# A change to a kernel

A Trainium2 kernel in raw Bass. Each change is traced through the code before it is run; then its result is given, and at the end why.

## The inputs

From the reference program:

~~~python
kernel_name = 'mk_xattn_ffn_d2_seqx_r4_22eaa5'
~~~

The reference program's inputs, by name, type and shape:

~~~text
x: float32 [4, 1024, 256]
ctx_1024: float32 [4, 77, 256]
mask_1x1xSxS2_fk1: float32 [1, 1, 1024, 77]
mask_Bx1xSxS2_bk1: bool [4, 1, 1024, 77]
L0_xattn_wq_w: float32 [256, 256]
L0_xattn_wq_b: float32 [256]
L0_xattn_wk_w: float32 [256, 256]
L0_xattn_wk_b: float32 [256]
L0_xattn_wv_w: float32 [256, 256]
L0_xattn_wv_b: float32 [256]
L0_xattn_wo_w: float32 [256, 256]
L0_xattn_wo_b: float32 [256]
L0_ffn_router: float32 [256, 8]
L0_ffn_experts_gate: float32 [8, 256, 128]
L0_ffn_experts_up: float32 [8, 256, 128]
L0_ffn_experts_down: float32 [8, 128, 256]
L0_ffn_shared_gate: float32 [256, 256]
L0_ffn_shared_up: float32 [256, 256]
L0_ffn_shared_down: float32 [256, 256]
L1_xattn_Wq: float32 [256, 256]
L1_xattn_bq: float32 [256]
L1_xattn_Wk: float32 [256, 256]
L1_xattn_bk: float32 [256]
L1_xattn_Wv: float32 [256, 256]
L1_xattn_bv: float32 [256]
L1_xattn_Wo: float32 [256, 256]
L1_xattn_bo: float32 [256]
L1_ffn_ln1_g: float32 [256]
L1_ffn_ln1_b: float32 [256]
L1_ffn_w1: float32 [1024, 256]
L1_ffn_b1: float32 [1024]
L1_ffn_ln2_g: float32 [1024]
L1_ffn_ln2_b: float32 [1024]
L1_ffn_w2: float32 [256, 1024]
L1_ffn_b2: float32 [256]
~~~

## The kernel

This version passes the check below. Parts that the changes do not touch are left out, as marked.

~~~python
from contextlib import ExitStack
import numpy as np
import concourse.bass as bass
from concourse import mybir
F32 = mybir.dt.float32
F32R = mybir.dt.float32r
BF16 = mybir.dt.bfloat16
U8 = mybir.dt.uint8
ALU = mybir.AluOpType
ACT = mybir.ActivationFunctionType
AX = mybir.AxisListType
P = 128
B, SQ, D = 4, 1024, 256
SK = 77
HEADS, DH = 16, 16
G = D // P
HG = HEADS // G
T = B * SQ // P
TB = SQ // P
CK = -(-HG * SK // P)
LASTK = HG * SK - (CK - 1) * P
QH = P // 4
PAIRS = HG // 2
ROWS_OF_HEADS = P // QH
HQ = HG // ROWS_OF_HEADS
NE, TOPK, DE, DS = 8, 2, 128, 256
CH = NE + DS // P
ST = 4
# ... lines 29 to 33 left out
TOKENS = T * P
REGION = TOKENS
HALF = GW // 2
NH = TOPK * TOKENS // HALF + NE
NQ = NH // 2
WC = 2 * G * D + 2 * D
# ... lines 40 to 59 left out
def count(eng, sem, n):
    if n > 0:
        eng.wait_ge(sem, n)
def lay_out_steps(step, lead, lag=0):
    for t in range(-lead, T + lag):
        step(t, t % 2, lambda k: 0 <= t + k < T)
def run_steps(eng, step, lead, lag=0):
    first, last = lag, T - lead
# ... lines 68 to 82 left out
def inverse_root(act, v, y, n, s_v, s_y):
# ... lines 84 to 86 left out
    act.activation(y, y, ACT.Exp, scale=-0.5).then_inc(s_y, 1)
def factors(dve, sb, tiles, v, y, n, s_y, s_f, to=("rs", "nm")):
# ... lines 89 to 108 left out
def keep_busy(pe, sb, bank, n):
    for _ in range(n):
        pe.matmul(bank[:, 0:P], sb["ident"][:], sb["ident"][:], start=True, stop=True, skip_group_check=True)
def norm_x(act, sb, t, done):
    act.activation(sb["ha"][:, t, :], sb["x"][:, t, :], ACT.Identity, scale=sb["rs_x"][:, t:t + 1],
                   bias=sb["nm_x"][:, t:t + 1]).then_inc(done, 1)
# ... lines 115 to 118 left out
def scale_x(pool, sb, t, step):
    pool.tensor_tensor(sb["ha"][:, t, :], sb["ha"][:, t, :], sb["g1"][:], ALU.mult).then_inc(step, 1)
def shift_x(pool, sb, t, n, step):
    pool.wait_ge(step, n)
    pool.tensor_tensor(sb["ha"][:, t, :], sb["ha"][:, t, :], sb["c1"][:], ALU.add).then_inc(step, 1)
# ... lines 124 to 132 left out
    tile = sb["ha"][:, t, :]
# ... lines 134 to 151 left out
def mixed_rows(dram, a, first, n):
    at = 1 + a * TOKENS + first * P
# ... lines 154 to 159 left out
def keys_phase(nc, dram, sb):
    with ExitStack() as ctx:
        sem = lambda n: taken(ctx, nc, sb, n + sb["tag"])
        sbt = lambda n, s, d=F32: ctx.enter_context(nc.sbuf_tensor(n + sb["tag"], s, d))
# ... lines 164 to 172 left out
        pst = lambda n, s: ctx.enter_context(nc.psum_tensor(n + sb["tag"], s, F32))
# ... lines 174 to 176 left out
        aw, bqkv, bo = sb["aw"][0], sb["bqkv"][0], sb["bo"][0]
# ... lines 178 to 182 left out
        def _(sp):
            sp.dma_start(sb["ctx"][:], drows(dram["ctx"])).then_inc(sb["att_in"][0], 16)
            sp.dma_start(sb["aw"][0][:], drows(dram["aw"][0])).then_inc(sb["att_in"][0], 16)
# ... lines 186 to 197 left out
        def _(pool):
            pool.memset(sb["ones"][:], 1.0).then_inc(s_c, 1)
            pool.memset(sb["hm8"][:], 1.0).then_inc(s_c, 1)
            pool.memset(sb["kmask"][:], 1.0).then_inc(s_c, 1)
            pool.memset(sb["ident"][:], 0.0).then_inc(s_c, 1)
            pool.memset(sb["lower"][:], 1.0).then_inc(s_c, 1)
            pool.wait_ge(s_c, 5)
            pool.affine_select(out=sb["hm8"][:], in_=sb["hm8"][:], compare_op=ALU.is_ge, fill=0.0,
                               base=0, pattern=[[-DH, HG]], channel_multiplier=1).then_inc(s_c, 1)
            pool.affine_select(out=sb["kmask"][:], in_=sb["kmask"][:], compare_op=ALU.is_ge, fill=0.0,
                               base=0, pattern=[[P, CK], [-SK, HG]], channel_multiplier=1).then_inc(s_c, 1)
            pool.wait_ge(s_c, 7)
            pool.affine_select(out=sb["hm8"][:], in_=sb["hm8"][:], compare_op=ALU.is_ge, fill=0.0,
                               base=DH - 1, pattern=[[DH, HG]], channel_multiplier=-1).then_inc(s_c, 1)
            pool.affine_select(out=sb["kmask"][:], in_=sb["kmask"][:], compare_op=ALU.is_ge, fill=0.0,
                               base=SK - 1, pattern=[[-P, CK], [SK, HG]], channel_multiplier=-1).then_inc(s_c, 1)
# ... lines 214 to 238 left out
        def _(act):
            for n in range(2):
                done = sb["att_in"][n]
                act.dma_start(sb["bqkv"][n][:], dram["bqkv"][n].rearrange("p (a g) -> p a g", g=G)).then_inc(done, 16)
                act.dma_start(sb["bo"][n][:], dram["bo"][n].broadcast_to([P, D])).then_inc(done, 16)
                if n == 0:
                    act.dma_start(sb["mask"][:], drows(dram["m0"])).then_inc(sb["m0_in"], 16)
            act.preload_act_table_set("natural_log_exp_and_others")
            arrived(act)
            for b in range(B):
# ... lines 249 to 253 left out
                act.activation(rep[b % 2][:, :, HG * SK:CK * P], sb["ctx"][:, :, 0:CK * P - HG * SK],
                               ACT.Copy).then_inc(s_rep, 1)
            inverse_root(act, vr[:], yr[:], 0, s_var, s_y)
        @block.vector
        def _(dve):
# ... lines 259 to 272 left out
            for k in range(G):
                last = dve.tensor_scalar(bvb[:, k, :], sb["ones"][:], bqkv[:, 2, k:k + 1], None, ALU.mult)
            last.then_inc(s_bvb, 1)
# ... lines 276 to 279 left out
            dve.tensor_scalar(sb["mask"][:], sb["mask"][:], NEG, None, ALU.mult).then_inc(s_m, 1)
# ... lines 281 to 283 left out
            for t in range(TB):
                last = dve.bn_stats(st[:, t, :], sb["x"][:, t, :])
            last.then_inc(s_bn, 1)
            values(2)
            dve.wait_ge(s_bn, 1)
            for t in range(TB):
                last = dve.bn_aggr(sb["mv"][:, t, :], st[:, t, :])
            last.then_inc(s_bn, 1)
# ... lines 292 to 296 left out
        def _(pe):
# ... lines 298 to 306 left out
            for b in range(B):
# ... lines 308 to 310 left out
                for c in range(CK):
                    h = first_pair(c) * QH
                    for k in range(G):
                        wv = aw[:, k, 2 * D:3 * D].rearrange("p (g w) -> p g w", g=G)[:, :, h:h + P // 2]
# ... lines 315 to 329 left out
def attention_phase(nc, dram, sb, layer):
    tag = sb["tag"]
    spent, sb["spent"] = sb["spent"] if layer else [], [] if layer else sb["spent"]
    with ExitStack() as ctx:
        sem = lambda n: taken(ctx, nc, sb, n + tag)
        sbt = lambda n, s, d=F32: ctx.enter_context(nc.sbuf_tensor(n + tag, s, d))
        pst = lambda n, s, d=F32: ctx.enter_context(nc.psum_tensor(n + tag, s, d))
        (early_st, early_mv, factor_step, powers_ok, gathered, padded, logged, refined, normed, xt_ps, xt_sb, q_ps, q_sb, scored, masked, maxed, shifted, exped, pt_ps, pt_sb,
         weighed, recips, o_norm, projected, biased, added, stated) = (sem(n) for n in (
             "early_st", "early_mv", "factor_step", "powers_ok", "gathered", "padded", "logged", "refined", "normed", "xt_ps", "xt_sb", "q_ps", "q_sb", "scored", "masked", "maxed", "shifted",
             "exped", "pt_ps", "pt_sb", "weighed", "recips", "o_norm", "projected", "biased", "added", "stated"))
# ... lines 341 to 344 left out
        NS = HG * SK
        QS = HQ * SK
        chunks = [(g, c) for g in range(G) for c in range(CK)]
        J = -(-len(chunks) // 4)
        pair = lambda n, s: [sbt(f"{n}{i}", s) for i in range(2)]
# ... lines 350 to 357 stand in the diff
            pt = [spare[:, i, :, :] for i in range(2)]
        else:
            pt = [buffer[:].rearrange("p (n w) -> p n w", w=P) for buffer in sb["rep"]]
        st = pair("st", [P, 6])
        pA = pst("pA", [P, 512])
        pO = pst("pO", [P, 512])
        pS = sb["pS"] if layer else pst("pS", [P, 4, 512])
        pT = pst("pT", [P, 2, 512])
        spare_half = lambda t: pT[:, (J * (t - 3) + J - 1) % 2, D:2 * D]
        joined = sem("joined")
        if layer == 1:
            s_m, s_abs, s_tot, s_q, s_clip, y_in = (sem(n) for n in (
# ... lines 370 to 372 left out
            rowsum, wsc, wabs = sbt("w_rowsum", [P, 4]), sbt("w_scale", [P, 2]), sbt("w_abs", [P, 2])
            halves = [slice(i * HID, (i + 1) * HID) for i in range(2)]
            yb = [sb["ha"][:, a * TB:(a + 1) * TB, :] for a in range(TOPK)]
            raw = [sb[n][:].rearrange("p k n -> p (k n)") for n in ("w1", "w2")]
            rounded = [sb[n][:].rearrange("p k n -> p (k n)") for n in ("q1", "q2")]
            ABS, TOTAL, ROWS = (4, 5, 6, 7), 8, (9, 11, 13, 15, 17, 19)
# ... lines 379 to 381 left out
        aw, bqkv, bo = sb["aw"][layer], sb["bqkv"][layer], sb["bo"][layer]
        X, K, V, sel, MV = sb["x"], sb["K"], sb["V"], sb["sel"], sb["mv"]
        batch = lambda b: slice(b * TB, (b + 1) * TB)
        four = lambda n: slice(n * ST, (n + 1) * ST)
        own_norm, moe_norm, mlp_norm = ("rs", "nm", "queries"), ("rs", "nm", "experts"), ("rs_x", "nm_x")
        if layer == 0:
            turns = [(batch(b), -1 if b == 1 else TB * (b - 1), own_norm) for b in range(1, B)]
            turns += [(batch(b), TB * (b + 1) + 3, moe_norm) for b in range(B - 1)]
# ... lines 390 to 409 left out
        def ahead(t):
# ... lines 411 to 413 left out
            if t in (-3, -1):
                return list(range(AHEAD, ST) if t == -3 else range(ST, TB))
            return [TB + t] if 0 <= t < T - TB else []
# ... lines 417 to 419 left out
        def _(sp):
            if layer == 0:
                rows = lambda ap: ap.rearrange("(k p) n -> p k n", p=P)
                sp.dma_start(sb["rt"][:], rows(dram["rt"])).then_inc(sb["moe_in"], 16)
                sp.dma_start(sb["aw"][1][:], rows(dram["aw"][1])).then_inc(sb["att_in"][1], 16)
# ... lines 425 to 427 left out
                for n in range(max(ZEROINGS, PIECES)):
# ... lines 429 to 432 left out
                    if n < ZEROINGS:
                        sp.wait_ge(added, n + 1)
                        sp.dma_start(dram["slots"][n * blocks * GW:(n + 1) * blocks * GW, :]
                                     .rearrange("(n p j) d -> p n (j d)", p=P, j=ST),
                                     sb["sx"][0][:].rearrange("p (a j) d -> p a (j d)", a=1).broadcast_to([P, blocks, ST * ROW])
                                     ).then_inc(sb["zeroed"], 16)
                sp.wait_ge(sb["zeroed"], 16 * ZEROINGS)
            else:
                rows = lambda ap: ap.rearrange("(k p) n -> p k n", p=P)
                for a in range(TOPK):
                    sp.dma_start(yb[a], mixed_rows(dram, a, TB, TB)).then_inc(y_in, 16)
                for name in ("w1", "w2"):
                    sp.dma_start(sb[name][:], rows(dram[name])).then_inc(sb["w_in"], 16)
                for name in MLP_ROWS:
                    sp.dma_start(sb[name][:], dram[name].broadcast_to(list(sb[name].shape))).then_inc(sb["mlp_in"], 16)
        @block.gpsimd
        def _(pool):
            clear_spent(pool, spent)
# ... lines 451 to 461 stand in the diff
                pool.tensor_tensor(X[:, t, :], X[:, t, :], bo[:], ALU.add).then_inc(biased, 1)
            def residue(n):
# ... lines 464 to 466 left out
            def join(n, a):
                own = slice(TB + 2 * n, TB + 2 * (n + 1))
# ... lines 469 to 472 left out
                pool.tensor_tensor(X[:, own, :], X[:, own, :], yb[a][:, 2 * n:2 * (n + 1), :], ALU.add).then_inc(joined, 1)
            def second_pair():
                own = X[:, AHEAD:ST, :]
# ... lines 476 to 478 left out
                for n in range(ST - AHEAD):
                    tile = X[:, AHEAD + n, :]
                    pool.tensor_tensor(tile, tile, sb["rep"][n][:, ST * D:(ST + 1) * D], ALU.add).then_inc(first_joined, 1)
            def second_half(a):
                of = X[:, ST:TB, :].rearrange("p t d -> p (t d)")
# ... lines 484 to 488 left out
            def rows_of(t):
                if t == ROWS[0]:
                    pool.wait_ge(sb["mlp_in"], 16 * len(MLP_ROWS))
                    pool.wait_ge(s_q, 2)
# ... lines 493 to 537 left out
            def close_norms(t):
                for n, (of, turn, to) in enumerate(turns):
                    if t == turn + 1:
                        if n == 0:
                            pool.wait_ge(powers_ok, 1)
                        wide = of.stop - of.start
# ... lines 544 to 555 stand in the diff
                if layer == 1 and t == -3:
                    second_pair()
                    second_half(0)
# ... lines 559 to 563 left out
            lay_out_steps(step, 3, 1)
        @block.tensor
        def _(pe):
            def turn_x(t, u):
                pe.wait_ge(normed, t + 1)
                count(pe, xt_sb, t)
                count(pe, pt_sb, J * (t - 3) + J - 2)
                for k in range(G):
                    mm = pe.transpose(spare_half(t)[:, k * P:(k + 1) * P], xn[u][:, k * P:(k + 1) * P], sb["ident"][:])
                mm.then_inc(xt_ps, 1)
# ... lines 574 to 579 stand in the diff
                                       xt[u][:, k * P:(k + 1) * P], start=(k == 0), stop=(k == G - 1),
                                       skip_group_check=True)
# ... lines 582 to 588 stand in the diff
                        mm = pe.matmul(pS[:, r, g * QS:(g + 1) * QS], q[u][own, g * P:(g + 1) * P],
                                       K[own, t // TB, g, :], start=True, stop=True, skip_group_check=True)
                mm.then_inc(scored, 1)
            def turn_p(t, u, j):
# ... lines 593 to 601 stand in the diff
                    g, c = chunks[n]
                    mm = pe.transpose(pT[:, (J * t + j) % 2, (n % 4) * P:(n % 4 + 1) * P],
# ... lines 604 to 610 stand in the diff
                        for what in range(2):
                            for c, h in rounds[r]:
                                own = slice(h * QH, (h + 1) * QH)
                                of = slice((h - first_pair(c)) * QH, (h - first_pair(c) + 1) * QH)
                                left = sel[:, c, of] if what else V[:, t // TB, g, c, of]
                                at = what * D + g * P
                                mm = pe.matmul(pO[own, at:at + P], left, pt[u][:, g * CK + c, :],
                                               start=(g == 0 and r == 0 and what == 0), stop=(r == 1),
                                               skip_group_check=True)
# ... lines 620 to 646 stand in the diff
                    pe.matmul(pS[:, n, :], sb["dg"][0][:], sb["b1"][:, n * 512:(n + 1) * 512], start=True, stop=False)
            def head_up():
                pe.wait_ge(head_copied, 1)
                pe.wait_ge(w_rounded, 2)
                for n in range(2):
                    for k in range(G):
                        mm = pe.matmul(pS[:, n, :], sb["qat_first"][:, 0, k, :], sb["q1"][:, k, n * 512:(n + 1) * 512],
                                       start=False, stop=(k == G - 1))
# ... lines 655 to 661 stand in the diff
                    turn_p(t, u, 0)
                    turn_p(t, u, 1)
                if has(2):
# ... lines 665 to 669 left out
                if layer == 0 and t == T:
                    turn_first()
                if layer == 1 and t == T - 1:
# ... lines 673 to 697 stand in the diff
                act.preload_act_table_set("natural_log_exp_and_others")
            def norm(t, u):
                count(act, factor_step, 4 * turned_by(t, own_norm))
                count(act, xt_ps, t - 1)
                act.activation(xn[u], X[:, t, :], ACT.Identity, scale=sb["rs"][:, t:t + 1],
                               bias=sb["nm"][:, t:t + 1]).then_inc(normed, 1)
            def xt_out(t, u):
# ... lines 705 to 715 stand in the diff
                act.wait_ge(pt_ps, J * t + j + 1)
                if layer == 1 and t == 0 and j == 0:
                    act.wait_ge(first_joined, ST - AHEAD + 1 + TOPK)
                lo, n = 4 * j, len(of_chunks(j))
                act.activation(pt[u][:, lo:lo + n, :].rearrange("p n t -> p (n t)"),
                               pT[:, (J * t + j) % 2, 0:n * P], ACT.Copy).then_inc(pt_sb, 1)
            def inverse(t, u):
                act.wait_ge(weighed, t + 1)
                act.activation(rc[u][:], pO[:, D:2 * D], ACT.Ln).then_inc(logged, 1)
                act.wait_ge(logged, t + 1)
                act.activation(rc[u][:], rc[u][:], ACT.Exp, scale=-1.0).then_inc(recips, 1)
            def round_weights(n):
                act.wait_ge(sb["raw_in"][n % RAW], 16 * (n // RAW + 1))
                act.activation(weight_piece(sb, 0, n), raw_part(sb, n % RAW), ACT.Copy).then_inc(sb["split_high"], 1)
            def step(t, u, has):
                if has(-1):
                    inverse(t - 1, 1 - u)
# ... lines 733 to 747 stand in the diff
                if j == 0:
                    act.wait_ge(sb["zeroed"], 16 * ZEROINGS)
                act.wait_ge(factor_step, 4 * turned_by(j, moe_norm))
                act.activation(sb["sx"][0][:, j, 0:D], X[:, j, :], ACT.Identity, scale=sb["rs"][:, j:j + 1],
                               bias=sb["nm"][:, j:j + 1]).then_inc(first_normed, 1)
            def high_first(j):
                act.wait_ge(first_turned, j + 1)
                act.activation(sb["xh_first"][opening(j)], turned_bank(j), ACT.Copy).then_inc(first_high, 1)
            def with_weights(t, u, has):
# ... lines 757 to 762 left out
                if layer == 1:
                    for n in normed_at(t):
                        if n == 0:
                            act.wait_ge(joined, ST * TOPK)
                        act.wait_ge(factor_step, 4 * turned_by(n, mlp_norm))
# ... lines 768 to 774 stand in the diff
                        act.wait_ge(sb["w_in"], 2 * 16)
                        act.activation(rounded[n][:, half], raw[n][:, half], ACT.Abs,
                                       accum_out=rowsum[:, ABS.index(t):ABS.index(t) + 1]).then_inc(s_abs, 1)
                    if t in ROUNDS:
# ... lines 779 to 781 left out
                        act.activation(rounded[n][:, half], raw[n][:, half], ACT.Copy, bias=-MAGIC).then_inc(w_rounded, 1)
            lay_out_steps(with_weights, 4, 1)
            if layer == 1:
# ... lines 785 to 811 stand in the diff
                dve.tensor_tensor(sums, sums, rc[u][:], ALU.mult).then_inc(refined, 1)
                dve.wait_ge(refined, 2 * t + 1)
                dve.scalar_tensor_tensor(rc[u][:], sums, -2.0, rc[u][:], ALU.add, ALU.mult).then_inc(refined, 1)
            def normalise(t, u):
                count(dve, projected, t - 1)
                dve.wait_ge(refined, 2 * t + 2)
                dve.scalar_tensor_tensor(ot[u][:], pO[:, 0:D], -1.0, rc[u][:], ALU.mult, ALU.mult).then_inc(o_norm, 1)
            def add(t):
                dve.wait_ge(projected, t + 1)
                dve.wait_ge(biased, t + 1)
                dve.tensor_tensor(X[:, t, :], pO[:, 0:D], X[:, t, :], ALU.add).then_inc(added, 1)
            def stats(t, u):
                dve.wait_ge(added, t + 1)
                dve.bn_stats(st[u][:], X[:, t, :]).then_inc(stated, 1)
            def gather(t, u):
                dve.wait_ge(stated, t + 1)
                dve.bn_aggr(MV[:, t, :], st[u][:]).then_inc(gathered, 1)
            def mask_of(b):
                of = sb["mask"][:, batch(b), :]
# ... lines 831 to 833 left out
            def early_stats(t):
                b = ahead(t)[0] // TB
# ... lines 836 to 843 left out
                for n in ahead(t):
                    dve.bn_stats(early[:, n, :], X[:, n, :]).then_inc(early_st, 1)
            def early_moments(t):
                dve.wait_ge(early_st, ahead(t)[-1] - FIRST + 1)
                for n in ahead(t):
# ... lines 849 to 855 stand in the diff
                dve.reciprocal(wsc[:], sb["wsi"][:]).then_inc(s_q, 1)
            def quantise(t):
                if t in SCALES:
                    n, half = SCALES.index(t) // 2, halves[SCALES.index(t) % 2]
                    dve.wait_ge(s_q, 3)
# ... lines 861 to 878 left out
            def aside(t):
                if ahead(t):
                    early_stats(t)
                    early_moments(t)
                if layer == 1:
                    quantise(t)
            def split_router():
                dve.wait_ge(sb["moe_in"], 16)
                high, low = sb["wrh"], sb["wrl"]
                dve.memset(high[:, :, NE:P].bitcast(F32), 0.0)
                dve.memset(low[:, :, NE:P].bitcast(F32), 0.0)
                dve.tensor_copy(high[:, :, 0:NE], sb["rt"][:]).then_inc(router_split, 1)
                dve.wait_ge(router_split, 1)
                dve.tensor_tensor(low[:, :, 0:NE], sb["rt"][:], high[:, :, 0:NE].bitcast(F32), ALU.subtract)
            def low_first(j):
                dve.wait_ge(first_high, j + 1)
                dve.tensor_tensor(sb["xl_first"][opening(j)], turned_bank(j), sb["xh_first"][opening(j)].bitcast(F32),
                                  ALU.subtract).then_inc(first_low, 1)
# ... lines 897 to 939 stand in the diff
    with ExitStack() as ctx:
        sem = lambda n: taken(ctx, nc, sb, n + tag)
        sbt = lambda n, s, d=F32: ctx.enter_context(nc.sbuf_tensor(n + tag, s, d))
        pst = lambda n, s, d=F32: ctx.enter_context(nc.psum_tensor(n + tag, s, d))
        (variances, roots, factor_step, const_ok, normed, xt_ps, xh_ok, xl_ok, l_ps, r_chain, dist, exped, sel_ok,
         place_ps, pos_rd, placed, gu_ps, silued, h_ok, hh_ok, hl_ok, dn_ps, added, tb, table_ok) = (sem(n) for n in (
             "variances", "roots", "factor_step", "const_ok", "normed", "xt_ps", "xh_ok", "xl_ok", "l_ps", "r_chain",
             "dist", "exped", "sel_ok", "place_ps", "pos_rd", "placed", "gu_ps", "silued", "h_ok", "hh_ok", "hl_ok",
             "dn_ps", "added", "tb", "table_ok"))
        (q_turned, q_high, q_low, q_meta, m_step, q_wg, q_gated, q_silued, q_mixed, q_hh, q_hl, q_down, q_out,
         ys_free, rows_free) = (sem(n) for n in (
             "q_turned", "q_high", "q_low", "q_meta", "m_step", "q_wg", "q_gated", "q_silued", "q_mixed",
             "q_hh", "q_hl", "q_down", "q_out", "ys_free", "rows_free"))
# ... lines 953 to 960 left out
        pair = lambda n, s, d=F32: [sbt(f"{n}{i}", s, d) for i in range(2)]
# ... lines 962 to 966 left out
        sg, hf = pair("sg", [P, GW]), pair("hf", [P, GW])
        hh, hl = pair("hh", [P, GW], F32R), pair("hl", [P, GW], F32R)
# ... lines 969 to 972 left out
        selb = pair("selb", [P, ST + 1, NE])
# ... lines 974 to 984 left out
        spill, aside = sbt("spill", [P, 2, ST]), pair("aside", [P, ST])
# ... lines 986 to 999 left out
        last, other = (NQ - 1) % 2, NQ % 2
        bK = pGU[other]
        bV = (pGU[last][:].rearrange("p a n -> p (a n)"), pD[:].rearrange("p j d -> p (j d)"))
        aw, bqkv, bo = sb["aw"][1], sb["bqkv"][1], sb["bo"][1]
        first = slice(0, AHEAD)
        block = ctx.enter_context(nc.Block())
        X = sb["x"][:].rearrange("p t d -> p (t d)")
        f32 = lambda ap: ap.bitcast(F32)
        RS, NM = sb["rs"], sb["nm"]
# ... lines 1009 to 1019 left out
        def _(sp):
# ... lines 1021 to 1026 left out
            for q in range(NQ):
# ... lines 1028 to 1030 left out
                for half in range(2):
                    n, to = 2 * q + half, sx[q % 2][:, half * (ST // 2):(half + 1) * (ST // 2), :]
                    at = sp.value_load(tab_row[0:1, n:n + 1], min_val=0, max_val=NE * REGION - HALF)
# ... lines 1034 to 1048 left out
        def _(pool):
# ... lines 1050 to 1052 left out
            for g in range(NG):
                pool.wait_ge(placed, g + 1)
                for j in range(ST):
                    for a in range(TOPK):
                        at = (g * TOPK + a) * ST + j
                        pool.indirect_dma_start(dram["slots"][:], bass.IndirectOffsetOnAxis(idx[:, at:at + 1], 0),
                                                rows[g % 2][:, j, :], None).then_inc(moved[g % 2][j], 16)
            for q in range(NQ):
                pool.wait_ge(q_out, q + 2)
                for j in range(ST):
                    at = q * ST + j
# ... lines 1064 to 1069 left out
        def _(pe):
# ... lines 1071 to 1105 left out
            def gate_up(s, u, c, a):
# ... lines 1107 to 1109 left out
                at = a * P
# ... lines 1111 to 1117 left out
            def down(s, c):
                n = 2 * s + c
                pe.wait_ge(hl_ok, n + 3)
                if c == 0:
                    pe.wait_ge(added, s + 1)
# ... lines 1123 to 1161 left out
            pe.wait_ge(added, NG + 1)
# ... lines 1163 to 1169 left out
            def quad_gate_up(q, u):
# ... lines 1171 to 1173 left out
                for half in range(2):
                    own = slice(half * HALF, (half + 1) * HALF)
                    for a in range(2):
                        for k in range(G):
                            at = k * D + a * P
# ... lines 1179 to 1182 left out
            def quad_down(q, u):
                pe.wait_ge(q_hl, q + 3)
                pe.wait_ge(q_out, q + 1)
                for j in range(ST):
                    if j % 2 == 0:
                        n = 2 * q + j // 2
                        at = pe.value_load(tab_w[0:1, n:n + 1], min_val=0, max_val=(NE - 1) * WC)
# ... lines 1190 to 1216 left out
            for b in range(B):
                pe.wait_ge(s_rep, b + 1)
                if b == 1:
                    pe.wait_ge(q_out, NQ + 1)
# ... lines 1221 to 1232 left out
        def _(act):
# ... lines 1234 to 1237 left out
            def norm(g, u, j):
# ... lines 1239 to 1242 left out
                act.activation(rows[u][:, j, 0:D], X[:, piece(t, D)], ACT.Identity, scale=RS[:, bass.ds(t, 1)],
                               bias=NM[:, bass.ds(t, 1)]).then_inc(normed, 1)
            def x_high(g, u, j):
                act.wait_ge(xt_ps, ST * g + j + 1)
                act.activation(xh[u][:, :, j * P:(j + 1) * P], pX[:, 0:D].rearrange("p (k n) -> p k n", k=G),
                               ACT.Copy).then_inc(xh_ok, 1)
            def logits_out(g):
                act.wait_ge(l_ps, g + 1)
                act.activation(lg[:], pL[:], ACT.Copy).then_inc(l_sb, 1)
            def replicate(b):
                c = sb["ctx"][:, :, b * SK:(b + 1) * SK].rearrange("p g (a n) -> p g a n", a=1)
                act.activation(copies[b].rearrange("p g (a n) -> p g a n", n=SK), c.broadcast_to([P, G, TURNS, SK]),
                               ACT.Copy).then_inc(s_rep, 1)
            def soft(g):
                act.wait_ge(dist, g + 1)
                act.activation(ex[:], ds_[:], ACT.Silu)
                act.activation(en[:], ds_[:], ACT.Silu, scale=-1.0).then_inc(exped, 1)
# ... lines 1260 to 1262 left out
            def high(s, c):
# ... lines 1264 to 1266 left out
                act.activation(hh[c][:], hf[c][:], ACT.Copy).then_inc(hh_ok, 1)
# ... lines 1268 to 1294 left out
            def quad_high(q, u, k):
                act.wait_ge(q_turned, 2 * q + k + 1)
                act.activation(xh[u][:, k, :], bX[k][:], ACT.Copy).then_inc(q_high, 1)
            def gate_up_weights(q, u):
                act.wait_ge(q_gated, q + 1)
                for half in range(2):
                    n = 2 * q + half
                    at = act.value_load(tab_w[0:1, n:n + 1], min_val=0, max_val=(NE - 1) * WC)
                    last = act.activation(wb[u][:, half, :], flat_w[:, bass.ds(at, 2 * G * D)], ACT.Copy)
                last.then_inc(q_wg, 1)
# ... lines 1305 to 1307 left out
            def quad_hh(q, u):
                act.wait_ge(q_mixed, q + 3)
                act.wait_ge(q_down, q + 1)
                act.activation(hh[u][:], hf[u][:], ACT.Copy).then_inc(q_hh, 1)
# ... lines 1312 to 1330 left out
        def _(dve):
# ... lines 1332 to 1335 left out
            dve.sem_inc(added, 1)
# ... lines 1337 to 1339 left out
            dve.sem_inc(q_out, 1)
# ... lines 1341 to 1355 left out
            def choose(g, u):
# ... lines 1357 to 1360 left out
                dve.tensor_reduce(top[:], lt[:], AX.X, ALU.max).then_inc(r_chain, 1)
# ... lines 1362 to 1373 left out
                dve.tensor_reduce(rank[:], gt[:], AX.X, ALU.add).then_inc(r_chain, 1)
# ... lines 1375 to 1379 left out
                for a in range(TOPK):
                    last = dve.tensor_scalar(chosen[:, a, :, :], rank[:], float(a), None, ALU.is_equal)
                last.then_inc(r_chain, 1)
            def describe(g, u):
                r = R * g
                dve.wait_ge(exped, g + 1)
# ... lines 1386 to 1396 left out
            def addresses(g):
# ... lines 1398 to 1403 left out
                for a in range(TOPK):
                    last = dve.tensor_tensor(chosen[:, a, :, :], chosen[:, a, :, :], posb[:], ALU.mult)
# ... lines 1406 to 1420 left out
            def add(s):
                dve.wait_ge(dn_ps, 2 * s + 4)
                xs = X[:, bass.ds(s * (ST * D), ST * D)]
                dve.tensor_tensor(xs, pD[:].rearrange("p j d -> p (j d)"), xs, ALU.add).then_inc(added, 1)
# ... lines 1425 to 1445 left out
            for k in range(G):
                last = dve.tensor_scalar(bvb[k], sb["ones"][:], bqkv[:, 2, k:k + 1], None, ALU.mult)
# ... lines 1448 to 1456 left out
                lambda: dve.tensor_tensor_scan(ends[:], sb["ones"][:, 0:NE], room[:], 0.0, ALU.mult, ALU.add),
# ... lines 1458 to 1546 left out
            for t in range(AHEAD):
                last = dve.bn_stats(st[:, t, :], sb["x"][:, t, :])
            last.then_inc(s_bn, 1)
            dve.wait_ge(s_bn, 1)
            for t in range(AHEAD):
                last = dve.bn_aggr(sb["mv"][:, t, :], st[:, t, :])
# ... lines 1553 to 1556 left out
def mlp_phase(nc, dram, sb):
    with ExitStack() as ctx:
        sem = lambda n: ctx.enter_context(nc.semaphore(n + "_m"))
        sbt = lambda n, s, d=F32: ctx.enter_context(nc.sbuf_tensor(n + "_m", s, d))
        pst = lambda n, s, d=F32: ctx.enter_context(nc.psum_tensor(n + "_m", s, d))
# ... lines 1562 to 1568 left out
        ha, sa, dg = sb["ha"], sb["sa"], sb["dg"]
        last = slice(T - ST, T)
# ... lines 1571 to 1581 left out
        pA = pst("pA", [P, 2, D])
# ... lines 1583 to 1789 left out
def build(nc, dram):
    with ExitStack() as ctx:
        sb = {"spent": []}
# ... lines 1793 to 1825 left out
        def attention_weights(stack, layer):
            for name, shape in (("aw", [P, G, 4 * D]), ("bqkv", [P, 3, G]), ("bo", [P, D])):
                sb[name][layer] = stack.enter_context(nc.sbuf_tensor(f"{name}{layer}", shape, F32))
# ... lines 1829 to 1845 left out
        sb["y_in"] = [ctx.enter_context(nc.semaphore(f"first_in{n}")) for n in range(3)]
# ... lines 1847 to 1865 left out
        sb["dg"] = [ctx.enter_context(nc.sbuf_tensor(f"dg{n}", [P, P], F32)) for n in range(2)]
# ... lines 1867 to 1869 left out
        sb["pS"] = ctx.enter_context(nc.psum_tensor("pS", [P, 4, 512], F32))
# ... lines 1871 to 1907 left out
~~~

## The check

Each version is built for the chip and then run in the instruction-level simulator with its race detector on. The run must end, and the outputs must be finite and agree with the reference within bounds. A version can fail by a data race, a semaphore race, a deadlock, NaN or inf, wrong values, a read of memory that it has not written, or a refusal by the build. The simulator fills memory that was never written with NaN and refuses most reads of bytes that still belong to an earlier tile.

## Change 1, to the kernel above

~~~diff
--- before.py
+++ after.py
@@ -350,8 +350,8 @@
         turned = sb["sx"][1][:].rearrange("p j d -> p (j d)")
         xn, xt = ([turned[:, (2 * n + i) * D:(2 * n + i + 1) * D] for i in range(2)] for n in range(2))
         q, ot, rc = (pair(n, [P, D]) for n in ("q", "ot", "rc"))
-        sm = pair("sm", [P, G, NS])
-        mx = pair("mx", [P, G, HG])
+        sm = pair("sm", [P, ROWS_OF_HEADS * G * QS])
+        mx = pair("mx", [P, HEADS])
         pr = pair("pr", [P, G, CK * P])
         if layer == 0:
             spare = sb["V1"][:].rearrange("p b g c w -> p (b g c w)").rearrange("p (u n w) -> p u n w", u=2, w=P)
@@ -451,11 +451,11 @@
             for u in range(2):
                 pool.memset(pr[u][:, :, NS:CK * P], 0.0).then_inc(padded, 1)
             pool.memset(powers[:], -0.5).then_inc(powers_ok, 1)
-            def shift(t, u, g):
-                pool.wait_ge(maxed, G * t + g + 1)
-                heads = sm[u][:, g, :].rearrange("p (h k) -> p h k", k=SK)
+            def shift(t, u):
+                pool.wait_ge(maxed, t + 1)
+                heads = sm[u][:].rearrange("p (h k) -> p h k", k=SK)
                 pool.tensor_tensor(heads, heads,
-                                   mx[u][:, g, :].rearrange("p (h a) -> p h a", a=1).broadcast_to([P, HG, SK]),
+                                   mx[u][:].rearrange("p (h a) -> p h a", a=1).broadcast_to([P, HEADS, SK]),
                                    ALU.subtract).then_inc(shifted, 1)
             def bias(t):
                 pool.wait_ge(normed, t + 1)
@@ -544,12 +544,11 @@
                         close_norm(pool, sb, of, vr[n][:, 0:wide], powers[:, 0:wide], n, factor_step, to)
             def step(t, u, has):
                 if has(1):
-                    shift(t + 1, 1 - u, 0)
+                    shift(t + 1, 1 - u)
                 close_norms(t)
                 if layer == 1:
                     between(t)
                 if has(1):
-                    shift(t + 1, 1 - u, 1)
                     bias(t + 1)
                 if layer == 1:
                     behind(t)
@@ -574,6 +573,7 @@
             def queries(t, u):
                 pe.wait_ge(xt_sb, t + 1)
                 count(pe, q_sb, t)
+                count(pe, added, t - 3)
                 for g in range(G):
                     for k in range(G):
                         mm = pe.matmul(pA[:, D + g * P:D + (g + 1) * P], aw[:, k, g * P:(g + 1) * P],
@@ -582,7 +582,7 @@
                 mm.then_inc(q_ps, 1)
             def scores(t, u):
                 pe.wait_ge(q_sb, t + 1)
-                count(pe, masked, G * t)
+                count(pe, masked, t)
                 for g in range(G):
                     for r in range(ROWS_OF_HEADS):
                         own = slice(r * QH, (r + 1) * QH)
@@ -593,9 +593,8 @@
                 if j == 0:
                     if t == 0:
                         pe.wait_ge(padded, 2)
-                    pe.wait_ge(exped, G * t + 1)
+                    pe.wait_ge(exped, t + 1)
                 if j == 1:
-                    pe.wait_ge(exped, G * t + 2)
                     pe.wait_ge(xt_sb, min(t + 3, T))
                 count(pe, pt_sb, J * t + j - 1)
                 for n in of_chunks(j):
@@ -604,7 +603,7 @@
                                       pr[u][:, g, c * P:(c + 1) * P], sb["ident"][:])
                 mm.then_inc(pt_ps, 1)
             def weigh(t, u):
-                count(pe, added, t)
+                count(pe, o_norm, t)
                 for g in range(G):
                     pe.wait_ge(pt_sb, J * t + g + 2)
                     for r in range(2):
@@ -620,27 +619,29 @@
                 mm.then_inc(weighed, 1)
             def project(t, u):
                 pe.wait_ge(o_norm, t + 1)
+                pe.wait_ge(q_sb, min(t + 4, T))
+                count(pe, added, t)
                 for k in range(G):
-                    mm = pe.matmul(pO[:, 0:D], ot[u][:, k * P:(k + 1) * P], aw[:, k, 3 * D:4 * D],
+                    mm = pe.matmul(pA[:, 0:D], ot[u][:, k * P:(k + 1) * P], aw[:, k, 3 * D:4 * D],
                                    start=(k == 0), stop=(k == G - 1), skip_group_check=True)
                 mm.then_inc(projected, 1)
             def turn_first():
-                pe.wait_ge(masked, G * T)
+                pe.wait_ge(masked, T)
                 for j in range(ST):
                     pe.wait_ge(first_normed, j + 1)
                     for k in range(G):
                         mm = pe.transpose(pS[:, j, k * P:(k + 1) * P], sb["sx"][0][:, j, k * P:(k + 1) * P], sb["ident"][:])
                     mm.then_inc(first_turned, 1)
             def head_turn():
-                pe.wait_ge(q_sb, T)
+                pe.wait_ge(masked, T)
                 pe.wait_ge(x_round, 2)
                 for n in range(2):
                     for k in range(G):
                         at = n * D + k * P
-                        mm = pe.transpose(pA[:, at:at + P], sb["ha"][:, n, k * P:(k + 1) * P], sb["ident"][:])
+                        mm = pe.transpose(pS[:, 2, at:at + P], sb["ha"][:, n, k * P:(k + 1) * P], sb["ident"][:])
                 mm.then_inc(head_turned, 1)
             def head_offset():
-                pe.wait_ge(masked, G * T)
+                pe.wait_ge(masked, T)
                 pe.wait_ge(sb["mlp_in"], 16 * len(MLP_ROWS))
                 pe.wait_ge(x_diag, 1)
                 for n in range(2):
@@ -655,7 +656,7 @@
                 mm.then_inc(sb["first_up"], 1)
             def total():
                 pe.wait_ge(s_abs, len(ABS))
-                pe.matmul(pA[:, 0:4], sb["ones"][:], rowsum[:], start=True, stop=True).then_inc(s_tot, 1)
+                pe.matmul(pO[:, 0:4], sb["ones"][:], rowsum[:], start=True, stop=True).then_inc(s_tot, 1)
                 pe.wait_ge(s_q, 1)
             def step(t, u, has):
                 if has(0):
@@ -673,25 +674,24 @@
                     head_turn()
                 if layer == 1 and t == T:
                     head_offset()
-                if has(-1):
-                    project(t - 1, 1 - u)
-                if layer == 1 and t == T:
-                    head_up()
                 if layer == 1 and t == TOTAL:
-                    pe.wait_ge(q_sb, t + 3)
+                    pe.wait_ge(o_norm, t)
                     total()
                 if has(2):
                     scores(t + 2, u)
                 if has(0):
                     weigh(t, u)
+                if has(-1):
+                    project(t - 1, 1 - u)
+                if layer == 1 and t == T:
+                    head_up()
                 if layer == 1 and t == -3:
                     keep_busy(pe, sb, pO, 1)
                 if layer == 1 and t == -2:
                     keep_busy(pe, sb, pO, 2)
             lay_out_steps(step, 4, 1)
             if layer == 0:
-                pe.wait_ge(q_sb, T)
-                keep_busy(pe, sb, pA, 6)
+                keep_busy(pe, sb, pO, 6)
         @block.scalar
         def _(act):
             if layer == 0:
@@ -705,11 +705,18 @@
                 act.wait_ge(xt_ps, t + 1)
                 count(act, q_ps, t - 1)
                 act.activation(xt[u], spare_half(t), ACT.Copy).then_inc(xt_sb, 1)
-            def exp(t, u, g):
-                act.wait_ge(shifted, G * t + g + 1)
-                if g == 0:
-                    count(act, pt_ps, J * (t - 1))
-                act.activation(pr[u][:, g, 0:NS], sm[u][:, g, :], ACT.Exp).then_inc(exped, 1)
+            def q_out(t, u):
+                act.wait_ge(q_ps, t + 1)
+                count(act, scored, t - 1)
+                for g in range(G):
+                    last = act.activation(q[u][:, g * P:(g + 1) * P], pA[:, D + g * P:D + (g + 1) * P], ACT.Identity,
+                                          bias=bqkv[:, 0, g:g + 1])
+                last.then_inc(q_sb, 1)
+            def exp(t, u):
+                act.wait_ge(shifted, t + 1)
+                count(act, pt_ps, J * (t - 1))
+                act.activation(pr[u][:, :, 0:NS].rearrange("p g (b n) -> p g b n", b=ROWS_OF_HEADS),
+                               sm[u][:].rearrange("p (b g n) -> p g b n", b=ROWS_OF_HEADS, g=G), ACT.Exp).then_inc(exped, 1)
             def pt_out(t, u, j):
                 if j == 0:
                     count(act, weighed, t - 1)
@@ -733,15 +740,16 @@
                 if has(0):
                     pt_out(t, u, 0)
                     pt_out(t, u, 1)
+                if has(2):
+                    q_out(t + 2, u)
+                if has(0):
                     pt_out(t, u, 2)
-                if has(1):
-                    exp(t + 1, 1 - u, 0)
                 if has(3):
                     xt_out(t + 3, 1 - u)
+                if has(1):
+                    exp(t + 1, 1 - u)
                 if layer == 0 and 0 <= t - SPLIT_FROM < PIECES:
                     round_weights(t - SPLIT_FROM)
-                if has(1):
-                    exp(t + 1, 1 - u, 1)
                 if has(4):
                     norm(t + 4, u)
             def norm_first(j):
@@ -768,7 +776,7 @@
                         norm_x(act, sb, n, x_normed)
                     if t == T - 1:
                         act.wait_ge(head_turned, 1)
-                        act.activation(sb["qat_first"][:].rearrange("p n k q -> p (n k q)"), pA[:], ACT.Copy,
+                        act.activation(sb["qat_first"][:].rearrange("p n k q -> p (n k q)"), pS[:, 2, :], ACT.Copy,
                                        bias=-MAGIC).then_inc(head_copied, 1)
                     if t in ABS:
                         n, half = ABS.index(t) // 2, halves[ABS.index(t) % 2]
@@ -785,27 +793,20 @@
                 act.preload_act_table_set("gelu_and_others")
         @block.vector
         def _(dve):
-            def mask(t, u, g):
+            def mask(t, u):
                 dve.wait_ge(scored, t + 1)
-                count(dve, exped, G * (t - 2) + g + 1)
-                if layer == 1 and t % TB == 0 and g == 0:
+                count(dve, exped, t - 1)
+                if layer == 1 and t % TB == 0:
                     dve.wait_ge(s_m, 2 * (t // TB) + 2)
                 every = sb["mask"][:, t if layer else t % TB, :].rearrange("p (a b k) -> p a b k", a=1, b=1)
-                dve.tensor_tensor(sm[u][:, g, :].rearrange("p (b h k) -> p b h k", b=ROWS_OF_HEADS, k=SK),
-                                  pS[:, :, g * QS:(g + 1) * QS].rearrange("p b (h k) -> p b h k", k=SK),
-                                  every.broadcast_to([P, ROWS_OF_HEADS, HQ, SK]),
+                dve.tensor_tensor(sm[u][:].rearrange("p (b h k) -> p b h k", b=ROWS_OF_HEADS, k=SK),
+                                  pS[:, :, 0:G * QS].rearrange("p b (h k) -> p b h k", k=SK),
+                                  every.broadcast_to([P, ROWS_OF_HEADS, G * HQ, SK]),
                                   ALU.min if layer else ALU.add).then_inc(masked, 1)
-            def largest(t, u, g):
-                dve.wait_ge(masked, G * t + g + 1)
-                dve.tensor_reduce(mx[u][:, g, :], sm[u][:, g, :].rearrange("p (h k) -> p h k", k=SK),
+            def largest(t, u):
+                dve.wait_ge(masked, t + 1)
+                dve.tensor_reduce(mx[u][:], sm[u][:].rearrange("p (h k) -> p h k", k=SK),
                                   AX.X, ALU.max).then_inc(maxed, 1)
-            def q_out(t, u):
-                dve.wait_ge(q_ps, t + 1)
-                count(dve, scored, t - 1)
-                dve.tensor_tensor(q[u][:].rearrange("p (g n) -> p g n", g=G),
-                                  pA[:, D:2 * D].rearrange("p (g n) -> p g n", g=G),
-                                  bqkv[:, 0, :].rearrange("p (g a) -> p g a", a=1).broadcast_to([P, G, P]),
-                                  ALU.add).then_inc(q_sb, 1)
             def refine(t, u):
                 dve.wait_ge(recips, t + 1)
                 sums = pO[:, D:2 * D]
@@ -849,7 +850,7 @@
                     dve.bn_aggr(MV[:, n, :], early[:, n, :]).then_inc(early_mv, 1)
             def scales():
                 dve.wait_ge(s_tot, 1)
-                dve.tensor_reduce(wabs[:], pA[:, 0:4].rearrange("p (n h) -> p n h", h=2), AX.X, ALU.add).then_inc(s_q, 1)
+                dve.tensor_reduce(wabs[:], pO[:, 0:4].rearrange("p (n h) -> p n h", h=2), AX.X, ALU.add).then_inc(s_q, 1)
                 dve.wait_ge(s_q, 1)
                 dve.tensor_scalar(sb["wsi"][:], wabs[:], 1.0 / (HID * D), 1e-5, ALU.mult, ALU.max).then_inc(s_q, 1)
                 dve.wait_ge(s_q, 2)
@@ -897,43 +898,38 @@
             def step(t, u, has):
                 if layer == 0 and t == T:
                     split_router()
+                if layer == 0 and t == T:
+                    split_router()
                 if layer == 1 and t == -4:
                     mask_of(0)
-                if has(1):
-                    largest(t + 1, 1 - u, 0)
-                if layer == 0 or t >= 0:
-                    aside(t)
+                if has(-2):
+                    add(t - 2)
                 if has(-1):
                     refine(t - 1, 1 - u)
                     normalise(t - 1, 1 - u)
-                if has(2):
-                    q_out(t + 2, u)
-                if has(1):
-                    largest(t + 1, 1 - u, 1)
+                if layer == 1 and t == TOTAL:
+                    scales()
+                if has(-2):
+                    stats(t - 2, u)
+                if layer == 0 or t >= 0:
+                    aside(t)
+                if has(-2):
+                    gather(t - 2, u)
                 if layer == 1 and t in (-2, -1):
                     aside(-3 if t == -2 else t)
                 if layer == 0 and t == T:
                     for j in range(ST - 1):
                         low_first(j)
-                if has(-1):
-                    add(t - 1)
+                if layer == 0 and t == T + 1:
+                    low_first(ST - 1)
                 if layer == 1:
                     first_units(t)
-                if layer == 1 and t == TOTAL:
-                    scales()
                 if layer == 1 and -2 <= t < B - 3:
                     mask_of(t + 3)
                 if has(2):
-                    mask(t + 2, u, 0)
-                if has(-1):
-                    stats(t - 1, 1 - u)
-                if has(2):
-                    mask(t + 2, u, 1)
-                if layer == 0 and t == T:
-                    low_first(ST - 1)
-                if has(-1):
-                    gather(t - 1, 1 - u)
-            lay_out_steps(step, 4, 1)
+                    mask(t + 2, u)
+                    largest(t + 2, u)
+            lay_out_steps(step, 4, 2)
 def moe_phase(nc, dram, sb):
     tag = sb["tag"]
     spent, sb["spent"] = sb["spent"], []
~~~

### Trace

1. The hunks, in order.
- `sm` becomes one row [P, 4·2·154 = 1232]; `mx` becomes [P, 16].
- Pool `shift`: one call per tile, waiting `maxed >= t+1`.
- PE `queries` gains `added >= t-3`; `scores` waits `masked >= t`; `turn_p` waits `exped >= t+1`; `weigh` waits `o_norm >= t`.
- `project` writes `pA[:, 0:D]` instead of `pO`, with waits on `q_sb` and `added`; it moves behind `weigh`.
- `turn_first`, `head_turn` and `head_offset` wait `masked >= T`; `head_turn` writes bank 2 of `pS`; `total` writes `pO`; the closing `keep_busy` uses `pO`.
- `q_out` moves from DVE to ACT; `exp` becomes one instruction; the ACT order changes.
- DVE `mask` and `largest` are merged per tile. `add`, `stats` and `gather` run one step later, with lag 2. `scales` reads `pO`. The block `if layer == 0 and t == T: split_router()` now stands twice.

2. Shapes. HG = 8, HQ = 2, QS = 154, NS = 616. `pS[:, :, 0:G * QS]` covers 308 columns in each of 4 banks, as h = 4 heads of 77. `sm` is laid out (b, g, hq, k). `exp` reads it as `p g b n` with n = 154 and writes `pr[u][:, g, b*154 + n]`, the old order inside each g. `mx` has 16 heads, matching 1232/77. Sizes are unchanged: 2·616 = 1232 and 2·8 = 16. Every operand has at most three free dimensions, and Pool touches only SBUF. This closes.

3. Can `sm`, `mx` or `pr` be overwritten early? `mask(t+2)` waits `exped >= t+1`, so `exp(t)` is done with `sm[u]`. That `exp` followed `shifted >= t+1`, so `mx[u]` has been read as well. `largest` waits `masked >= t+1` before it reads `sm`, and `shift` waits `maxed`. `exp(t)` waits `pt_ps >= 3(t-1)`, which covers all transposes of tile t-2, the last to read `pr[u]`. With CK = 5, the 10 chunks give J = 3. Ordered.

4. Bank `pA` holds the queries in D:2D and the projection in 0:D. At PE step t = 10, `queries(12)` waits `added >= 9`, so `add(8)`, the last read of columns 0:D, is over. ACT `q_out(12)` reads after `q_ps >= 13`. `project(9)` waits `q_sb >= 13`, so that read is over too, and `added >= 9`. DVE `add(9)` waits `projected >= 10`. Then `queries(13)` waits `added >= 10`. No two engines meet in this bank, and the start flags clear no unfinished group.

5. Bank `pO`: `weigh(10)` waits `o_norm >= 10`, so `normalise(9)` is done. It stands behind `refined`, which stands behind `recips` and ACT's Ln read. The closing `keep_busy` on `pO` comes after `project(T-1)`, which waited `o_norm >= T`. `total()` at t = 8 waits `o_norm >= 8`, and PE then waits `s_q >= 1` before `weigh(8)`, so `scales` has read `pO`. Closed.

6. Does the new order make a cycle? DVE step 10 runs `add(8)`, whose `project(8)` is at PE step 9. It then runs `refine(9)`, which needs ACT `inverse(9)` and PE `weigh(9)` from step 9. PE step 10 needs `add(8)` for `queries(12)`, ACT `q_out(12)` for `scores(12)`, and `normalise(9)` for `weigh(10)`. ACT issues `q_out(12)` after `pt_out(10, ·, 1)`, which needs only the two `turn_p` calls in front. At the tail, `project(31)` waits `added >= 31`, met by `add(30)` at DVE step T = 32, ahead of `low_first`. `add(31)` runs at step 33. For total, `scales()` at step 8 follows `normalise(7)`, which PE awaits. No cycle shows in the printed lines; the placement of `norm_first` and `high_first` is left out.

7. ACT `q_out`: `q[u]` of tile t-2 is protected by `scored >= t-1`. `bqkv[:, 0, g:g+1]` is a [P, 1] bias with one value per output partition, the same addition as before. Both layers' `bqkv` are loaded in the keys phase. The two activations of the pair write disjoint columns, and the increment is on the second, behind the first in ACT's FIFO. Closed.

8. `head_turn` waits `masked >= 32`, so DVE has finished every `pS` read. It fills bank 2, ACT copies bank 2 to `qat_first`, and `head_offset` and `head_up` use banks 0 and 1. Separate banks and the `head_turned` wait close this.

9. The doubled block. At layer 0, t = 32, `split_router()` runs twice in a row on DVE. First trip:
- memsets of `high` and `low` columns NE:P;
- `dve.tensor_copy(high[:, :, 0:NE], sb["rt"][:]).then_inc(router_split, 1)`, 0 to 1;
- `dve.wait_ge(router_split, 1)`;
- the subtract into `low[:, :, 0:NE]`, reading `high`.

This trip is ordered. Does the second trip's wait still cover its own copy? The second `tensor_copy` writes `high[:, :, 0:NE]` again and raises `router_split` from 1 to 2. The wait is still `wait_ge(router_split, 1)`, already met by the first copy. The second subtract therefore issues directly behind the second copy and reads the bytes that copy writes.

10. Does queue order on DVE close it? The Trainium skill's VectorE page says the DRAIN does not make a same-engine read-after-write safe and that a semaphore or an intervening DVE op removes the stale read. Between this copy and this subtract there is only the satisfied wait, no DVE op. No other wait stands between them. The rewritten values equal the old ones, so the result would stay right, but the accesses are unordered and a race detector judges ordering.

11. Is it a semaphore race instead? The first increment is already observed before the second copy issues, so the threshold 1 has one provider, the first copy. The stale wait leaves the read of `high` without an edge. That is a memory race.

12. Weighing. The bank exchange between `pA` and `pO`, the merged softmax steps and the lagged `add` all close on printed waits. The repeated `split_router()` does not: its second read of `high` is unordered with its second write on every schedule, since the threshold is a constant 1. It is met in layer 0's last steps, before anything in layer 1. The forecast is a data race reported on the router's high half.

Verdict before the run: it fails with a data race (chance of passing: 5 in 100).

### Result

The version failed with a data race.

~~~text
PsumBankConflict: PSUM bank conflict (core 0): DVE READ(pO_a0) and the earlier Activation READ(pO_a0) both use PSUM bank 1, partitions 0-31, and nothing orders them: the earlier instruction is Activation instruction #46 and engine DVE is only synchronized with Activation instructions through #42.
Prior Instruction I-3058 : ACT Activation wait:S[weighed_a0]>=2 out=[dt.float32@rc1_a0_set:[[256, 128], [1, 256]]] in=[dt.float32@pO_a0_set+256:[[512, 128], [1, 256]], 0, 1, 0] func=ActivationFunctionType.Ln  update:S[logged_a0]++1
Current Instruction I-3854 : DVE TensorTensor wait:S[biased_a0]>=1 out=[dt.float32@x_set:[[8192, 128], [1, 256]]] in=[dt.float32@pO_a0_set:[[512, 128], [1, 256]], dt.float32@x_set:[[8192, 128], [1, 256]]] op=AluOpType.add  update:S[added_a0]++1
~~~

## Trying a fix

The message says that DVE TensorTensor I-3854, waiting `biased_a0>=1` and raising `added_a0`, reads `pO_a0` columns 0 to 255. It names the earlier ACT Ln I-3058, waiting `weighed_a0>=2`, which reads `pO_a0+256` in PSUM bank 1. These are `add(0)` and `inverse(1)`. At DVE step 2 `add(0)` stands ahead of `refine(1)`, whose `recips` wait would order them. Change 1 sent `project` to `pA[:, 0:D]` and left `add` reading `pO[:, 0:D]`; step 4 wrongly places that read in `pA`. The operand is also wrong data. The repair must make the consumer follow its producer; another wait would leave the wrong operand. The doubled `split_router()` of steps 9 to 11 is a second fault, so its extra call goes too.

~~~diff
--- before.py
+++ after.py
@@ -821,5 +821,5 @@
                 dve.wait_ge(projected, t + 1)
                 dve.wait_ge(biased, t + 1)
-                dve.tensor_tensor(X[:, t, :], pO[:, 0:D], X[:, t, :], ALU.add).then_inc(added, 1)
+                dve.tensor_tensor(X[:, t, :], pA[:, 0:D], X[:, t, :], ALU.add).then_inc(added, 1)
             def stats(t, u):
                 dve.wait_ge(added, t + 1)
@@ -897,6 +897,4 @@
                                   ALU.subtract).then_inc(first_low, 1)
             def step(t, u, has):
-                if layer == 0 and t == T:
-                    split_router()
                 if layer == 0 and t == T:
                     split_router()
~~~

With `add` on `pA`, `queries(t+2)` waits for `add(t-2)`, and `project(t-1)` waits for `q_out(t+2)`, so ACT and DVE reads of that bank are ordered through PE. One `split_router()` call leaves its single copy counted by `router_split >= 1`. The patch adds no wait, hence no new cycle. The remaining risk lies in left-out lines, such as the placement of `high_first` against the moved `low_first`, and looks small. Chance of passing: 87 in 100.

The patched version passed the check.

The run confirms both hunks together: with `add` reading `pA[:, 0:D]` and one `split_router()` call, the check passes, though the patched version was not run on a chip. The patch cures the fault, adds no wait and keeps the merged softmax and the lagged `add`; it gives up only the repeated call. The second hunk was not tested alone, so the race it removes is not proven by a run.

## Why change 1 failed

A consumer has to follow its producer to the new bank. Here `add` got neither its operand nor its order, since the waits on `projected` and `added` guard the columns of `pA`.

Before the change, the projection itself wrote `pO`, `add(t - 1)` followed `refine(t - 1)` in DVE's queue, and `weigh` waited `added >= t`. Those orders protected the read.

A chip would be harmed: the Trainium skill's PSUM page says two engines reading one bank and quadrant at once raise `PSUM_COLLISION` and mostly return wrong data. The wrong operand harms it whatever the timing.

The trace in hindsight. The forecast of a data race was right, but by another cause: steps 9 to 12 rest on the doubled `split_router()`, while the message names `add`.

Step 4 is false in "`added >= 9`, so `add(8)`, the last read of columns 0:D, is over": in the failing version `add` never reads `pA`.

Step 5 is false in "Closed.": it does not list `add` among the readers of bank `pO`. Step 12 is false in "The bank exchange between `pA` and `pO`, the merged softmax steps and the lagged `add` all close on printed waits": the read in `add` was not exchanged.

The stale wait `router_split >= 1` is a real doubt on the printed lines, but the failing run stopped before it and the patched version drops the second call, so no run tested it. Step 6 left `norm_first` and `high_first` open; the patched version passed with their order as the change left it.

To carry over. When a change moves a result to another PSUM bank, list every reader of that result, including functions the diff leaves untouched, and check that each reads it from the new bank and is ordered there.
